# A change to a kernel

A Trainium2 kernel in raw Bass. Each change is traced through the code before it is run; then its result is given, and at the end why.

## The inputs

The reference program's inputs, by name, type and shape:

~~~text
x: float32 [1250, 1024]
src: int32 [20000]
dst: int32 [20000]
L0_gnn_ln_in_g: float32 [1024]
L0_gnn_ln_in_b: float32 [1024]
L0_gnn_W1: float32 [1024, 512]
L0_gnn_b1: float32 [512]
L0_gnn_W2: float32 [512, 256]
L0_gnn_b2: float32 [256]
L0_gnn_layer_Wa: float32 [3, 256, 256]
L0_gnn_layer_ba: float32 [3, 256]
L0_gnn_layer_Wb: float32 [3, 256, 256]
L0_gnn_layer_bb: float32 [3, 256]
L0_gnn_layer_ng: float32 [3, 256]
L0_gnn_layer_nb: float32 [3, 256]
L0_gnn_Wd1: float32 [256, 512]
L0_gnn_bd1: float32 [512]
L0_gnn_Wd2: float32 [512, 1024]
L0_gnn_bd2: float32 [1024]
L0_gnn_out_g: float32 [1024]
L0_gnn_out_b: float32 [1024]
L1_gnn_W_self0: float32 [1024, 1024]
L1_gnn_W_neigh0: float32 [1024, 1024]
L1_gnn_b0: float32 [1024]
L1_gnn_W_self1: float32 [1024, 1024]
L1_gnn_W_neigh1: float32 [1024, 1024]
L1_gnn_b1: float32 [1024]
~~~

## The kernel

This version passes the check below. Parts that the changes do not touch are left out, as marked.

~~~python
import concourse.bass as bass
from concourse import mybir
ALU = mybir.AluOpType
ACT = mybir.ActivationFunctionType
AX = mybir.AxisListType
F32 = mybir.dt.float32
F32R = mybir.dt.float32r
BF16 = mybir.dt.bfloat16
F16 = mybir.dt.float16
I32 = mybir.dt.int32
N, E = 1250, 20000
D, H, B, LAYERS = 1024, 512, 256, 3
NT = 125
T = N // NT
# ... lines 15 to 17 left out
KD, KH, KB = D // 128, H // 128, B // 128
CH = 418
NCH = -(-N // CH)
NW = CH * NCH
EPS = 1e-5
HALVES = ((0, 0), (0, 1), (1, 0))
def raw(ap):
    return ap.bitcast(F32)
class Map:
    def __init__(self, nc, start):
        self.nc, self.at = nc, start
    def __call__(self, name, shape, dt):
        size = 2 if dt in (BF16, F16) else 4
        for n in shape[1:]:
            size *= n
        t = self.nc.alloc_sbuf_tensor_at(name, list(shape), dt, offset=self.at)
        self.at += -(-size // 32) * 32
        return t
def newton_rstd(dve, done, count, rstd, var_eps, root, scratch):
    dve.reciprocal(rstd, root).then_inc(done, 1)
    dve.wait_ge(done, count + 1)
    dve.tensor_tensor(scratch, rstd, rstd, ALU.mult).then_inc(done, 1)
    dve.wait_ge(done, count + 2)
    dve.tensor_tensor(scratch, scratch, var_eps, ALU.mult).then_inc(done, 1)
    dve.wait_ge(done, count + 3)
    dve.tensor_scalar(scratch, scratch, -0.5, 1.5, ALU.mult, ALU.add).then_inc(done, 1)
    dve.wait_ge(done, count + 4)
    dve.tensor_tensor(rstd, rstd, scratch, ALU.mult).then_inc(done, 1)
    dve.wait_ge(done, count + 5)
def carry_waits(eng, carried):
    eng.sem_inc(carried, 1)
def norm_stats(dve, step, count, stats, mean_var, var_eps, var_ready, halves, carried):
    for h, half in enumerate(halves):
        dve.bn_stats(stats[:, h, :], half).then_inc(step, 1)
    dve.wait_ge(step, count + len(halves))
    carry_waits(dve, carried)
    dve.bn_aggr(mean_var, stats).then_inc(step, 1)
    dve.wait_ge(step, count + len(halves) + 1)
    dve.tensor_scalar(var_eps, mean_var[:, 1:2], EPS, None, ALU.add).then_inc(var_ready, 1)
def norm_shift(dve, shift, mean_var, rstd, norm_ready):
    dve.scalar_tensor_tensor(out=shift, in0=mean_var[:, 0:1], scalar=-1.0, in1=rstd,
                             op0=ALU.mult, op1=ALU.mult).then_inc(norm_ready, 1)
def graph_block(nc, block, sem, io, s):
# ... lines 61 to 68 left out
    var_ready, root_ready, norm_ready, dve_step = (sem("var_ready"), sem("root_ready"),
        sem("norm_ready"), sem("dve_step"))
# ... lines 71 to 77 left out
    at = Map(nc, s.wide_at)
# ... lines 79 to 86 left out
    at = Map(nc, hot_at)
# ... lines 88 to 90 left out
    at = Map(nc, s.stage_at)
# ... lines 92 to 100 left out
    var_eps, root, rstd, shift = [[at(f"{n}{u}", [128, 1], F32) for u in range(2)]
                                  for n in ("var_eps", "root", "rstd", "shift")]
    scratch = at("scratch", [128, 1], F32)
# ... lines 104 to 109 left out
    w_f32 = nc.alloc_sbuf_tensor_at("w_first", [128, 1024], F32, offset=s.turned_at + 1024)
# ... lines 111 to 118 left out
    def _(sp):
# ... lines 120 to 122 left out
        for to, name in ((iota[0:EC, :], "iota"), (s.ident[:, :], "ident"), (s.ln_gb[:, :, :], "ln_gb")):
# ... lines 124 to 126 left out
        for n in range(2):
            if n:
                sp.wait_ge(w_ready, n)
            sp.dma_start(w_f32[:, :], io["w_units"][n, :, :]).then_inc(w_in, 16)
        def send_turned(i, u):
# ... lines 132 to 135 left out
            sp.dma_start(raw(s.at_[0:NT, :, bass.ds(t * NT, NT)]), at_stage[u][0:NT, :, :]).then_inc(at_placed[u], 16)
        def send_eye(i, u):
            t = 2 * i + u
            sp.wait_ge(at_placed[u], 16 * i + 32)
            carry_waits(sp, s.carried)
# ... lines 141 to 154 left out
    def _(act):
        xt_view = [p[:, 0:4 * NT].rearrange("p (k n) -> p k n", k=4) for p in ps_x]
        at_view = [p[0:NT, 0:4 * NT].rearrange("p (k n) -> p k n", k=4) for p in ps_a]
        def take_root(t, u):
            act.wait_ge(var_ready, t + 1)
            act.activation(root[u][0:NT, :], var_eps[u][0:NT, :], ACT.Sqrt).then_inc(root_ready, 1)
        def norm_tile(i, u, last):
            t = 2 * i + u
            act.wait_ge(norm_ready, t + 1)
            act.wait_ge(x_in[u], 16 * i + 16)
            act.wait_ge(xhat_read, t + 1)
            act.activation(xhat[0:NT, :], x_rows[u][0:NT, :], ACT.Identity, bias=shift[u][0:NT, :],
                           scale=rstd[u][0:NT, :]).then_inc(xhat_ready, 1)
# ... lines 168 to 170 left out
        def read_counts(i, u):
            t = 2 * i + u
            act.wait_ge(counts_done, t + 1)
            for b, (c0, c1) in enumerate(COLS):
                act.activation(counts[u][0:NT, c0:c1], ps_counts[b][0:NT, 0:c1 - c0], ACT.Identity,
                               accum_out=deg_part[0:NT, b, bass.ds(t, 1)]).then_inc(counts_out, 1)
        def affine(i, u):
# ... lines 178 to 180 left out
            for k in range(KD):
                act.activation(xt_f32[:, k, :], xt_view[k // 4][:, k % 4, :], ACT.Identity,
                               bias=s.ln_gb[:, 1, k:k + 1], scale=s.ln_gb[:, 0, k:k + 1]).then_inc(xt_affine, 1)
# ... lines 184 to 192 left out
        for u in range(2):
            act.sem_inc(at_stored[u], 16)
            act.sem_inc(at_placed[u], 16)
# ... lines 196 to 204 left out
        def tile(i, u, load, ahead):
            t = 2 * i + u
            read_counts(i, u)
            norm_tile(i + u, 1 - u, not load)
            if ahead:
                take_root(t + 2, u)
            affine(i, u)
            stage_turned(i + u - 1, 1 - u)
# ... lines 213 to 224 left out
    def _(pool):
        pool.memset(zeros[0:EC, :], 0.0).then_inc(zeroed, 1)
        pool.memset(raw(s.at_[:, :, N:NW]), 0.0).then_inc(zeroed, 1)
        for hl in range(2):
            pool.memset(raw(s.xn[:, hl, :, N:NW]), 0.0).then_inc(zeroed, 1)
        for n in range(2):
            pool.wait_ge(w_in, 16 * (n + 1))
            pool.tensor_copy(s.wring[:, n, 0, :], w_f32[:, :]).then_inc(w_hi, 1)
# ... lines 233 to 235 left out
        def split(t):
            cols = bass.ds(t * NT, NT)
            pool.wait_ge(xt_affine, KD * (t + 2))
            pool.tensor_copy(s.xn[:, 0, :, cols], xt_f32[:, :, :]).then_inc(xt_hi, 1)
# ... lines 240 to 242 left out
        def add_eye(i, u):
# ... lines 244 to 246 left out
            pool.tensor_tensor(eye_block[u][0:NT, :], at_stage[u][0:NT, bass.ds(t, 1), :].rearrange("p a n -> p (a n)"),
                               s.ident[0:NT, 0:NT], ALU.add).then_inc(at_eye, 1)
        pool.sem_inc(xt_split, 1)
        for u in range(2):
            pool.sem_inc(eye_placed[u], 16)
        pool.sem_inc(at_eye, 2)
# ... lines 253 to 262 left out
    def _(dve):
# ... lines 264 to 268 left out
        def normalizer(t, u):
            dve.wait_ge(var_ready, t + 1)
            dve.wait_ge(root_ready, t + 1)
# ... lines 272 to 274 left out
        def hot(t):
            first, last, before = load_range(dve, t)
            with dve.Fori(first, last) as q:
                step = q + before
                slot = dve.snap(step & (RING - 1))
                dve.wait_ge(hot_free, step)
# ... lines 281 to 306 left out
        up, down, last, first, width, before = [row[0:1, j * T:(j + 1) * T] for j in range(6)]
# ... lines 308 to 310 left out
        dve.tensor_scalar(first, down, -1.0, float(Q), ALU.mult, ALU.add).then_inc(rng_step, 1)
# ... lines 312 to 315 left out
        dve.tensor_tensor(width, last, first, ALU.subtract).then_inc(rng_step, 1)
# ... lines 317 to 319 left out
        for t in range(1, T):
            dve.tensor_tensor(before[:, t:t + 1], before[:, t - 1:t], width[:, t - 1:t], ALU.add).then_inc(rng_step, 1)
            n += 1
            dve.wait_ge(rng_step, n)
        dve.tensor_copy(ranges_i[0:1, 0:T], first).then_inc(ranges, 1)
        dve.tensor_copy(ranges_i[0:1, T:2 * T], last).then_inc(ranges, 1)
        dve.scalar_tensor_tensor(out=ranges_i[0:1, 2 * T:3 * T], in0=before, scalar=float(Q), in1=first,
                                 op0=ALU.add, op1=ALU.subtract).then_inc(ranges, 1)
# ... lines 328 to 340 left out
        dve.tensor_tensor(s.deg[0:NT, :], deg_part[0:NT, 0, :], deg_part[0:NT, 1, :], ALU.add).then_inc(deg_step, 1)
        dve.wait_ge(deg_step, 1)
        dve.tensor_tensor(s.deg[0:NT, :], s.deg[0:NT, :], deg_part[0:NT, 2, :], ALU.add).then_inc(deg_step, 1)
# ... lines 344 to 346 left out
        dve.reciprocal(s.deg_inv[0:NT, :], s.deg[0:NT, :]).then_inc(deg_step, 1)
    @block.tensor
    def _(pe):
# ... lines 350 to 355 left out
        pe.sem_inc(hot_free, Q + RING - 1)
        pe.sem_inc(hot_ready, Q - 1)
        pe.sem_inc(xhat_read, 1)
        pe.sem_inc(xt_affine, KD)
        pe.sem_inc(at_out, 3)
# ... lines 361 to 363 left out
        def count(t):
            first, last, before = load_range(pe, t)
# ... lines 366 to 368 left out
            with pe.Fori(first, last) as q:
                step = q + before
                slot = pe.snap(step & (RING - 1))
                pe.wait_ge(hot_ready, step)
# ... lines 373 to 382 left out
        def turn_norm(t):
            pe.wait_ge(xhat_ready, t + 1)
            pe.wait_ge(xt_affine, KD * (t + 1))
# ... lines 386 to 410 left out
def encoder_block(nc, block, sem, io, s):
# ... lines 412 to 421 left out
    at = Map(nc, s.stage_at)
    w_f32 = at("w_f32", [128, 1024], F32)
# ... lines 424 to 432 left out
    at = Map(nc, s.xn_at)
# ... lines 434 to 449 left out
    GROUPS = ((0, EARLY), (EARLY, T))
# ... lines 451 to 461 left out
    def _(sp):
        sp.dma_start(s.biases[:, :], io["biases"]).then_inc(vec_in, 16)
        for i in range(LAYERS):
            sp.dma_start(bb_row[0:NT, i, :], io["bb"][i:i + 1, :].to_broadcast([NT, B])).then_inc(vec_in, 16)
        for n in range(2, UNITS):
            if n >= 3:
                sp.wait_ge(w_ready, n)
            sp.dma_start(w_f32[:, :], io["w_units"][n, :, :]).then_inc(w_in, 16)
# ... lines 470 to 474 left out
        sp.dma_start(w_f32[:, :], io["Wd2"][2 * 128:3 * 128, :]).then_inc(wd_in[2], 16)
# ... lines 476 to 478 left out
    def _(pool):
        def halves(n, slot):
            pool.wait_ge(w_in, 16 * (n + 1))
            carry_waits(pool, s.carried)
            pool.tensor_copy(s.wring[:, slot, 0, :], w_f32[:, :]).then_inc(w_hi, 1)
# ... lines 484 to 486 left out
        def layer(i, last):
# ... lines 488 to 494 left out
        pool.sem_inc(w_in, 32)
        pool.sem_inc(w_hi, 2)
        pool.sem_inc(w_ready, 2)
        pool.sem_inc(h_added, 2)
# ... lines 499 to 502 left out
        for k in range(KH):
            hi, lo = [s.w_self[:, h, k * D:(k + 1) * D] for h in range(2)]
            pool.wait_ge(wd_hi, k + 1)
            pool.tensor_tensor(lo, wd_f32[k % 3][:, :], raw(hi), ALU.subtract).then_inc(wd_ready, 1)
    @block.scalar
    def _(act):
        def relu(n, j, bias):
            act.wait_ge(z_mm, n + 1)
            act.wait_ge(z_split, n + 1)
            carry_waits(act, s.carried)
            act.activation(act_out[j % 2][:, :], ps_z[j % 2][:, 0:CH], ACT.Relu,
                           bias=s.biases[:, bass.ds(bias, 1)]).then_inc(z_out, 1)
# ... lines 515 to 520 left out
        def turned(i, t):
            act.wait_ge(t_mm, T * i + t + 1)
            act.wait_ge(h_added, T * i + t + 1)
            carry_waits(act, s.carried)
            for k in range(KB):
                act.activation(z_new[t % 2][:, k, :], ps_t[t % 2][:, k * NT:(k + 1) * NT], ACT.Relu,
                               bias=s.biases[:, bass.ds(NB + KB * i + k, 1)],
                               scale=s.biases[:, bass.ds(NG + KB * i + k, 1)]).then_inc(t_out, 1)
        def roots(i, group):
            lo, hi = GROUPS[group]
            act.wait_ge(b_var, 2 * i + group + 1)
            act.activation(b_rt[0:NT, lo:hi], b_ve[0:NT, lo:hi], ACT.Sqrt).then_inc(b_root, 1)
# ... lines 533 to 540 left out
        def wd2_high(k):
            hi = s.w_self[:, 0, k * D:(k + 1) * D]
            act.wait_ge(wd_in[k % 3], 16 * (k // 3 + 1))
            act.activation(hi, wd_f32[k % 3][:, :], ACT.Copy).then_inc(wd_hi, 1)
        def layer(i, last):
# ... lines 546 to 565 left out
        for j in range(ZC):
            act.wait_ge(z_mm, KH * NCH + j + 1)
            k, cols = chunk(j)
            act.activation(h_f32[:, k, cols], ps_z[j % 2][:, 0:CH], ACT.Identity,
                           bias=s.biases[:, B2 + k:B2 + k + 1]).then_inc(z_out, 1)
# ... lines 571 to 578 left out
    def _(dve):
        def split(n, dst_hi, dst_lo, src):
            dve.wait_ge(z_out, n + 1)
            dve.tensor_copy(dst_hi, src).then_inc(z_hi, 1)
            dve.wait_ge(z_hi, n + 1)
            dve.tensor_tensor(dst_lo, src, raw(dst_hi), ALU.subtract).then_inc(z_split, 1)
        def g_low(i, t):
            dve.wait_ge(g_hi, T * i + t + 1)
            dve.tensor_tensor(gn[0:NT, 1, t, :], ps_g[t % 4][0:NT, 0:B], raw(gn[0:NT, 0, t, :]),
                              ALU.subtract).then_inc(g_lo, 1)
        def h_low(i, t):
            dve.wait_ge(h_hi, T * i + t + 1)
            dve.tensor_tensor(ht[:, 1, :, nodes(t)], h_f32[:, :, nodes(t)], raw(ht[:, 0, :, nodes(t)]),
                              ALU.subtract).then_inc(h_ready, 1)
# ... lines 593 to 599 left out
        def variances(i, group):
            lo, hi = GROUPS[group]
            dve.wait_ge(b_stats, T * i + hi)
            carry_waits(dve, s.carried)
            for t in range(lo, hi):
                dve.bn_aggr(b_mv[0:NT, t, :], b_st[0:NT, t, :]).then_inc(b_step, 1)
            dve.wait_ge(b_step, (T + 10) * i + hi + 5 * group)
            dve.tensor_scalar(b_ve[0:NT, lo:hi], b_mv[0:NT, lo:hi, 1], EPS, None, ALU.add).then_inc(b_var, 1)
        def normalize(i, group):
            lo, hi = GROUPS[group]
            dve.wait_ge(b_var, 2 * i + group + 1)
            dve.wait_ge(b_root, 2 * i + group + 1)
            newton_rstd(dve, b_step, (T + 10) * i + hi + 5 * group, b_rs[0:NT, lo:hi], b_ve[0:NT, lo:hi],
                        b_rt[0:NT, lo:hi], b_scr[0:NT, lo:hi])
            for t in range(lo, hi):
                dve.tensor_scalar(zb[0:NT, t, :], zb[0:NT, t, :], b_mv[0:NT, t, 0:1], b_rs[0:NT, t:t + 1],
                                  ALU.subtract, ALU.mult).then_inc(b_norm, 1)
        def layer(i, last):
            for j in range(ZC):
                k, cols = chunk(j)
# ... lines 620 to 647 left out
        def split_wide(j):
            k, c = j % KH, j // KH
            hi, lo = [s.wide[:, hl, k, c * CH:(c + 1) * CH] for hl in range(2)]
            split(ZD + j, hi, lo, act_out[j % 2][:, :])
        dve.sem_inc(z_split, 2)
        dve.wait_ge(vec_in, 16 * (1 + LAYERS))
        for landed, count in s.turned_landed:
            dve.wait_ge(landed, count)
        with dve.Fori(0, KH // 2) as i:
            for j in range(2 * NCH):
                cols = bass.ds((j % NCH) * CH, CH)
                hi, lo = [s.wide[:, hl, bass.ds(2 * i + j // NCH, 1), cols] for hl in range(2)]
                hi, lo = [x.rearrange("p a n -> p (a n)") for x in (hi, lo)]
                split(2 * NCH * i + j, hi, lo, act_out[j % 2][:, :])
        for j in range(ZC):
            k, cols = chunk(j)
# ... lines 664 to 670 left out
    def _(pe):
# ... lines 672 to 689 left out
        def with_counts(i, j):
            m, cols = chunk(j)
# ... lines 692 to 707 left out
        def turn(i, lo, hi):
            for t in range(lo, hi):
# ... lines 710 to 716 left out
        def last_dense(c):
            wd1 = s.wring[:, SLOT[UNIT_WD1], :, :].rearrange("p h (k m) -> p h k m", k=KB)
            cols = slice(c * CH, (c + 1) * CH)
            pe.wait_ge(h_ready, T * (LAYERS - 1) + min(T, -(-(c + 1) * CH // NT)))
            for m in range(KH):
                j = KH * c + m
                pe.wait_ge(z_split, ZD + j + 1)
                mm = dense(ps_z[j % 2][:, 0:CH], lambda h, k: wd1[:, h, k, m * 128:(m + 1) * 128],
                           lambda h, k: ht[:, h, k, cols], KB)
                mm.then_inc(z_mm, 1)
        def layer(i, last):
# ... lines 728 to 744 left out
            pe.sem_inc(w_free, 1)
        with pe.Fori(0, KH // 2) as i:
            for u in range(2):
                w = s.wring[:, u, :, :].rearrange("p h (k m) -> p h k m", k=KD)
                pe.wait_ge(w_ready, 2 * i + u + 1)
                for c in range(NCH):
                    j = u * NCH + c
                    cols = slice(c * CH, (c + 1) * CH)
                    pe.wait_ge(z_split, 2 * NCH * i + j + 1)
                    mm = dense(ps_z[j % 2][:, 0:CH], lambda h, k: w[:, h, k, :], lambda h, k: s.xn[:, h, k, cols], KD)
                    mm.then_inc(z_mm, 1)
                pe.wait_ge(z_mm, 2 * NCH * i + (u + 1) * NCH)
                pe.sem_inc(w_free, 1)
# ... lines 758 to 761 left out
        for j in range(ZC):
            m, cols = chunk(j)
            if j >= 2:
                pe.wait_ge(z_out, done + j - 1)
            mm = dense(ps_z[j % 2][:, 0:CH], lambda h, k: w2[:, h, k, m * 128:(m + 1) * 128],
                       lambda h, k: s.wide[:, h, k, cols], KH)
            mm.then_inc(z_mm, 1)
        pe.wait_ge(z_mm, done + ZC)
        pe.sem_inc(w_free, 1)
        pe.wait_ge(w_ready, UNIT_WA + 1)
        for t in range(T):
            pe.wait_ge(z_split, done + 2 + KB * (((t + 1) * NT - 1) // CH + 1))
            if t >= 4:
                pe.wait_ge(g_lo, t - 3)
            g_tile(t, weights(SLOT[UNIT_WA], 0))
        pe.wait_ge(g_mm, T)
        pe.sem_inc(w_free, 1)
        for landed, count in s.turned_landed:
            pe.wait_ge(landed, count)
# ... lines 781 to 794 stand in the diff
    gain_row, bias_row = at("gain_row", [128, D], F32), at("bias_row", [128, D], F32)
    bd_f32 = at("bd_f32", [128, D], F32)
# ... lines 797 to 808 stand in the diff
        for u in range(2):
            sp.dma_start(xr[u][0:NT, :], io["x"][u * NT:(u + 1) * NT, :]).then_inc(x_in[u], 16)
        sp.dma_start(gain_row[0:NT, :], io["out_g"].to_broadcast([NT, D])).then_inc(row_in, 16)
# ... lines 812 to 818 stand in the diff
                t = 2 * i + u
                sp.wait_ge(xo_ready, t + 1)
# ... lines 821 to 941 stand in the diff
            for c in range(2):
                out = banks[2 * (t % 2) + c][0:NT, :]
                for h in range(2):
                    pe.matmul(out, ones[0:1, 0:NT], bd[0:1, h, 512 * c:512 * c + 512], start=(h == 0), stop=False)
                for k in range(KH):
                    for p, (a, b) in enumerate(HALVES):
                        mm = pe.matmul(out, s.wide[:, a, k, t * NT:(t + 1) * NT],
                                       s.w_self[:, b, k * D + 512 * c:k * D + 512 * c + 512],
# ... lines 950 to 957 stand in the diff
    a_in = [sem("a_in0"), sem("a_in1")]
    o_mm, o_biased, o_resid, o_done, o_relu = (sem("o_mm"), sem("o_biased"), sem("o_resid"),
        sem("o_done"), sem("o_relu"))
    o_out = [sem("o_out0"), sem("o_out1")]
    res_in = [sem("res_in0"), sem("res_in1")]
    w_in, w_hi, w_ready = [sem("sw_in0"), sem("sw_in1")], sem("sw_hi"), sem("sw_ready")
    f_step, f_var, f_root, f_norm, f_normed = sem("f_step"), sem("f_var"), sem("f_root"), sem("f_norm"), sem("f_normed")
    g = nc.alloc_sbuf_tensor_at("g_rows", [128, 2, T, 512], F32R, offset=s.g_at)
    at = Map(nc, s.late_at)
# ... lines 967 to 975 stand in the diff
    f_mv = at("f_mv", [128, 2], F32)
    f_ve, f_rt, f_sc = [at(f"f_{n}", [128, 1], F32) for n in ("ve", "rt", "sc")]
    f_rs, f_sh = [[at(f"f_{n}{u}", [128, 1], F32) for u in range(2)] for n in ("rs", "sh")]
    assert at.at <= nc.sbuf_usable_end, at.at
    ps_t, ps_g, ps_self, ps_a = s.banks[0:2], s.banks[2:4], s.banks[4:6], s.banks[6:8]
    HF = T // 2
    PHASES = [(l, hf, agg) for l in range(2) for hf in range(2) for agg in range(2)]
    def counted(phase):
# ... lines 984 to 991 stand in the diff
                src = io["x2_dram"] if l == 0 else io["h1_dram"]
# ... lines 993 to 1000 stand in the diff
                        sp.wait_ge(turned, l * T + t + 1)
                        sp.dma_start(rows[u][0:NT, :], src[bass.ds((t + 2) * NT, NT), :]).then_inc(rows_in[u], 16)
            if agg:
                with sp.Fori(0, HF) as i:
                    for u in range(2):
                        t = 2 * i + u
                        sp.wait_ge(o_mm, o0 + t + 1)
                        sp.dma_start(raw(a_st[u][0:NT, :, :]),
                                     io["at_dram"][bass.ds(t, 1), :, :, :].rearrange("a p k d -> p (a k) d"))\
                          .then_inc(a_in[u], 16)
                        if l == 1:
                            sp.wait_ge(o_out[u], 16 * (T + 1) + 16 * HF * hf + 16 * i)
                            sp.dma_start(res[u][0:NT, 0, :], io["x2_dram"][bass.ds(t * NT, NT), 512 * hf:512 * hf + 512])\
                              .then_inc(res_in[u], 16)
# ... lines 1015 to 1017 left out
    def _(pool):
        for phase, (l, hf, agg) in enumerate(PHASES):
            if phase == 0:
                continue
            w = io["w_self" if agg else "w_neigh"]
            to = s.w_self if agg else s.w_neigh
            for u in range(2):
                pool.dma_start(w_f32[u][:, :], w[l, hf, u]).then_inc(w_in[u], 16)
            if phase >= 2:
                pool.wait_ge(h_used, T * (phase - 1) + 2)
            for k in range(KD):
                u = k % 2
                c = KD * (phase - 1) + k
                hi, lo = [to[:, h, k * 512:(k + 1) * 512] for h in range(2)]
                pool.wait_ge(w_in[u], 16 * (c // 2 + 1))
                pool.tensor_copy(hi, w_f32[u][:, :]).then_inc(w_hi, 1)
                pool.wait_ge(w_hi, c + 1)
                pool.tensor_tensor(lo, w_f32[u][:, :], raw(hi), ALU.subtract).then_inc(w_ready, 1)
                pool.wait_ge(w_ready, c + 1)
                if k + 2 < KD:
                    pool.dma_start(w_f32[u][:, :], w[l, hf, k + 2]).then_inc(w_in[u], 16)
    def through(eng, phase, stage, tile):
# ... lines 1040 to 1042 left out
        with eng.Fori(0, HF - 1) as i:
# ... lines 1044 to 1052 left out
    def _(act):
        def stage(phase, i, u):
            n0, g0, o0 = counted(phase)
            t = 2 * i + u
            cols = bass.ds(t * NT, NT)
            if phase % 4 == 0:
                l = phase // 4
                act.wait_ge(turned, l * T + t + 1)
                carry_waits(act, s.carried)
                for b in range(2):
                    act.activation(ht[:, 4 * b:4 * b + 4, cols],
# ... lines 1064 to 1067 left out
            carry_waits(act, s.carried)
            act.activation(st[u][:, 0, :, :], ht[:, :, cols], ACT.Copy).then_inc(st_hi, 1)
        def tile(phase, i, u):
            l, hf, agg = PHASES[phase]
            n0, g0, o0 = counted(phase)
            t = 2 * i + u
            rows_t = bass.ds(t * NT, NT)
            if not agg:
                act.wait_ge(h_used, n0 + t + 3)
                carry_waits(act, s.carried)
                act.activation(g[0:NT, 0, bass.ds(t, 1), :].rearrange("p a n -> p (a n)"), ps_g[u][0:NT, :],
                               ACT.Copy).then_inc(g_hi, 1)
            elif l == 0:
                act.wait_ge(o_done, o0 + t + 3)
                act.activation(o[u][0:NT, :], o[u][0:NT, :], ACT.Relu).then_inc(o_relu, 1)
                act.wait_ge(o_relu, o0 + t + 1)
                act.dma_start(io["h1_dram"][rows_t, 512 * hf:512 * hf + 512], o[u][0:NT, :]).then_inc(o_out[u], 16)
            elif hf == 0:
                act.wait_ge(o_done, o0 + t + 3)
                act.dma_start(io["y_dram"][rows_t, :], o[u][0:NT, :]).then_inc(o_out[u], 16)
            else:
                act.wait_ge(f_var, t + 1)
                act.activation(f_rt[0:NT, :], f_ve[0:NT, :], ACT.Sqrt).then_inc(f_root, 1)
                act.wait_ge(f_norm, t + 1)
                for h, y in enumerate((res[u][0:NT, 1, :], o[u][0:NT, :])):
                    act.activation(rows[u][0:NT, 512 * h:512 * h + 512], y, ACT.Identity, bias=f_sh[u][0:NT, :],
                                   scale=f_rs[u][0:NT, :]).then_inc(f_normed, 1)
                act.wait_ge(f_normed, 2 * t + 2)
                act.dma_start(io["out"][rows_t, :], rows[u][0:NT, :]).then_inc(o_out[u], 16)
        act.wait_ge(bias_in, 32)
        for u in range(2):
            act.sem_inc(o_out[u], 16)
        act.sem_inc(ht_ready, 1)
# ... lines 1101 to 1105 left out
    def _(dve):
        def stage(phase, i, u):
# ... lines 1108 to 1110 left out
            dve.tensor_tensor(st[u][:, 1, :, :], ht[:, :, bass.ds(t * NT, NT)], raw(st[u][:, 0, :, :]),
                              ALU.subtract).then_inc(st_ready, 1)
        def tile(phase, i, u):
            l, hf, agg = PHASES[phase]
            n0, g0, o0 = counted(phase)
            t = 2 * i + u
            if not agg:
                hi, lo = [g[0:NT, h, bass.ds(t, 1), :].rearrange("p a n -> p (a n)") for h in range(2)]
                dve.wait_ge(g_hi, g0 + t + 1)
                dve.tensor_tensor(lo, ps_g[u][0:NT, :], raw(hi), ALU.subtract).then_inc(g_lo, 1)
                return
            dve.wait_ge(h_used, n0 + t + 3)
            dve.wait_ge(o_out[u], 16 * (HF * (o0 // T) + i) + 16)
            dve.tensor_tensor(o[u][0:NT, :], ps_self[u][0:NT, :], b_rows[0:NT, l, 512 * hf:512 * hf + 512],
                              ALU.add).then_inc(o_biased, 1)
            dve.wait_ge(o_biased, o0 + t + 1)
            if l == 1:
                n = HF * hf + (1 + hf) * i + (1 + hf)
                dve.wait_ge(res_in[u], 16 * n)
                dve.tensor_tensor(o[u][0:NT, :], o[u][0:NT, :], res[u][0:NT, 0, :], ALU.add).then_inc(o_resid, 1)
                dve.wait_ge(o_resid, T * hf + t + 1)
            dve.wait_ge(o_mm, o0 + t + 3)
            dve.scalar_tensor_tensor(out=o[u][0:NT, :], in0=ps_a[u][0:NT, :], scalar=s.deg_inv[0:NT, bass.ds(t, 1)],
                                     in1=o[u][0:NT, :], op0=ALU.mult, op1=ALU.add).then_inc(o_done, 1)
            if l == 1 and hf == 1:
                dve.wait_ge(o_done, o0 + t + 3)
                norm_stats(dve, f_step, 8 * t, f_st[0:NT, :, :], f_mv[0:NT, :], f_ve[0:NT, :], f_var,
                           [res[u][0:NT, 1, :], o[u][0:NT, :]], s.carried)
                dve.wait_ge(f_var, t + 1)
                dve.wait_ge(f_root, t + 1)
                newton_rstd(dve, f_step, 8 * t + 3, f_rs[u][0:NT, :], f_ve[0:NT, :], f_rt[0:NT, :], f_sc[0:NT, :])
                norm_shift(dve, f_sh[u][0:NT, :], f_mv[0:NT, :], f_rs[u][0:NT, :], f_norm)
        dve.sem_inc(g_lo, 2)
        dve.sem_inc(o_done, 2)
        dve.wait_ge(bias_in, 32)
# ... lines 1146 to 1148 left out
    def _(pe):
        def turn(l, i, u):
            t = 2 * i + u
            pe.wait_ge(rows_in[u], 16 * (HF * l + i) + 16)
            pe.wait_ge(ht_ready, 2 * (l * T + t) + 1)
            for k in range(KD):
                mm = pe.transpose(ps_t[k // 4][:, (k % 4) * NT:(k % 4 + 1) * NT],
                                  rows[u][0:NT, k * 128:(k + 1) * 128], s.ident[0:NT, 0:NT])
            mm.then_inc(turned, 1)
        def product(out, u, w):
            for k in range(KD):
                for p, (a, b) in enumerate(HALVES):
                    mm = pe.matmul(out, st[u][:, a, k, :], w[:, b, k * 512:(k + 1) * 512],
                                   start=(k == 0 and p == 0), stop=(k == KD - 1 and p == 2))
            return mm
        def tile(phase, i, u):
            l, hf, agg = PHASES[phase]
            n0, g0, o0 = counted(phase)
            t = 2 * i + u
            pe.wait_ge(st_ready, n0 + t + 1)
            if not agg:
                pe.wait_ge(g_lo, g0 + t + 1)
                product(ps_g[u][0:NT, :], u, s.w_neigh).then_inc(h_used, 1)
                return
            pe.wait_ge(o_done, o0 + t + 1)
            product(ps_self[u][0:NT, :], u, s.w_self).then_inc(h_used, 1)
            pe.wait_ge(g_lo, g0 + 2)
            pe.wait_ge(a_in[u], 16 * (HF * (o0 // T) + i) + 16)
            for k in range(T):
                for h in range(2):
                    mm = pe.matmul(ps_a[u][0:NT, :], a_st[u][0:NT, k, :], g[0:NT, h, k, :],
                                   start=(k == 0 and h == 0), stop=(k == T - 1 and h == 1))
            mm.then_inc(o_mm, 1)
# ... lines 1182 to 1184 left out
        pe.sem_inc(h_used, 2)
        pe.sem_inc(o_mm, 2)
        for phase in range(len(PHASES)):
            if phase > 0:
                pe.wait_ge(w_ready, KD * phase)
# ... lines 1190 to 1192 left out
def places(nc):
    s = Places()
    at = Map(nc, -(-nc.sbuf_base // 32) * 32)
    s.ident = at("ident", [128, 128], F32)
    s.deg_inv = at("deg_inv", [128, T], F32)
    s.deg = at("deg", [128, T], F32)
    s.ln_gb = at("ln_gb", [128, 2, KD], F32)
    s.biases = at("biases", [128, 4 + 2 + 3 * 2 * LAYERS + 4], F32)
    s.wide_at = at.at
    s.wide = at("wide", [128, 2, KH, NW], F32R)
    s.wide_end = s.at_at = at.at
    s.at_ = at("a_turned", [128, T, NW], F32R)
    s.xn_at = at.at
    s.xn = at("x_norm", [128, 2, KD, NW], F32R)
    s.ring_at = at.at
    s.wring = at("weight_slots", [128, 2, 2, 1024], F32R)
    s.stage_at = at.at
    s.g_at = s.wide_at
# ... lines 1211 to 1217 stand in the diff
def layout(inputs):
    import numpy as np
    a = {name: np.asarray(v) for name, v in inputs.items()}
    g = {name[len("L0_gnn_"):]: v for name, v in a.items() if name.startswith("L0_gnn_")}
    def cols(v):
        return v.reshape(-1, 128).T
    def pair(first, second):
        return np.stack([first, second]).reshape(2, KB, 128, B).transpose(2, 0, 1, 3).reshape(1, 128, 1024)
    empty = np.zeros((B, B), np.float32)
    out = {
        "x": a["x"],
        "src_t": a["src"].reshape(C, EC).T,
        "dst_t": a["dst"].reshape(C, EC).T,
        "pair_weights": np.broadcast_to(np.stack([np.arange(C) // 2 + 1, Q - np.arange(C) // 2])
# ... lines 1232 to 1234 left out
        "biases": np.concatenate([cols(g["b1"]), cols(g["b2"])] + [cols(g[n]) for n in
                                 ("layer_ba", "layer_ng", "layer_nb")] + [cols(g["bd1"])], 1),
        "bb": g["layer_bb"],
        "w_units": np.concatenate([
            g["W1"].reshape(KD, 128, KH, 128).transpose(2, 1, 0, 3).reshape(KH, 128, 1024),
# ... lines 1240 to 1245 left out
        "w_self": np.stack([a["L1_gnn_W_self0"], a["L1_gnn_W_self1"]]).reshape(2, KD, 128, 2, 512).transpose(0, 3, 1, 2, 4),
        "w_neigh": np.stack([a["L1_gnn_W_neigh0"], a["L1_gnn_W_neigh1"]]).reshape(2, KD, 128, 2, 512).transpose(0, 3, 1, 2, 4),
        "sage_b": np.stack([a["L1_gnn_b0"], a["L1_gnn_b1"]]),
        "ln_gb": np.stack([cols(g["ln_in_g"]), cols(g["ln_in_b"])], 1),
    }
    return {name: np.ascontiguousarray(v) for name, v in out.items()}
def program(nc, io):
    s = places(nc)
    for stage in (graph_block, encoder_block, decoder_block, sage_block):
        with nc.Block() as block:
            stage(nc, block, nc.alloc_semaphore, io, s)
def kernel(**inputs):
# ... lines 1258 to 1262 left out
    io = {name: nc.dram_tensor(name, a.shape, mybir.dt.from_np(a.dtype), kind="ExternalInput").ap()
          for name, a in arrays.items()}
    for name, shape in (("at_dram", (T, NT, T, NT)), ("x2_dram", (N, D)), ("h1_dram", (N, D)), ("y_dram", (N, 512))):
        io[name] = nc.dram_tensor(name, shape, F32, kind="Internal").ap()
    io["out"] = nc.dram_tensor("out", (N, D), F32, kind="ExternalOutput").ap()
# ... lines 1268 to 1270 left out
~~~

## The check

Each version is built for the chip and then run in the instruction-level simulator with its race detector on. The run must end, and the outputs must be finite and agree with the reference within bounds. A version can fail by a data race, a semaphore race, a deadlock, NaN or inf, wrong values, a read of memory that it has not written, or a refusal by the build. The simulator fills memory that was never written with NaN and refuses most reads of bytes that still belong to an earlier tile. The race detector takes semaphore waits and drains, with what follows from them, as order. Queue order serves between TensorE's matmuls and transposes, except in the row-tile case below; on another engine it does not order a compute instruction's write after an earlier compute instruction's read, whatever the distance. It also counts as data races, when nothing orders them, two engines on one PSUM bank and 32-partition quadrant, reads included; two matmuls from different row tiles of one tiling mode into one bank and quadrant; and two Pool instructions in which different Q7 cores both read or both write the same 16 partitions, the cores being counted from each operand's start partition. A wait on an engine's compute instruction covers its earlier compute instructions. Most reads of SBUF or PSUM bytes last written under another tensor's name are refused, padding included.

## Change 1, to the kernel above

~~~diff
--- before.py
+++ after.py
@@ -781,14 +781,12 @@
         over_layers(pe, layer)
 def decoder_block(nc, block, sem, io, s):
     x_in = [sem("dx_in0"), sem("dx_in1")]
-    row_in, bias_split, bias_hi, ones_set = sem("row_in"), sem("bias_split"), sem("bias_hi"), sem("ones_set")
-    y_mm, y_added, xo_ready, y_scaled, y2_added = (sem("y_mm"), sem("y_added"), sem("xo_ready"),
-        sem("y_scaled"), sem("y2_added"))
-    step = [sem("dec_step1"), sem("dec_step2")]
-    var_ready = [sem("dec_var1"), sem("dec_var2")]
-    root_ready = [sem("dec_root1"), sem("dec_root2")]
-    norm_ready = [sem("dec_norm1"), sem("dec_norm2")]
-    normed = [sem("dec_normed1"), sem("dec_normed2")]
+    row_in, bias_split, bias_hi, const_set = sem("row_in"), sem("bias_split"), sem("bias_hi"), sem("const_set")
+    y_mm, y_added, xo_ready, z1_ready, z2_ready = (sem("y_mm"), sem("y_added"), sem("xo_ready"),
+        sem("z1_ready"), sem("z2_ready"))
+    mean_ready, sq_ready, root_ready, rstd_step, rstd_ready = [[sem(f"dec_{n}{j}") for j in range(2)]
+        for n in ("mean_ready", "sq_ready", "root_ready", "rstd_step", "rstd_ready")]
+    shift_ready, x2_ready = sem("shift_ready"), sem("x2_ready")
     x2_out = [sem("x2_out0"), sem("x2_out1")]
     wn_in, wn_hi, wn_ready = [sem("wn_in0"), sem("wn_in1")], sem("wn_hi"), sem("wn_ready")
     at = Map(nc, s.late_at)
@@ -797,12 +795,30 @@
     bd = at("bd", [128, 2, D], F32R)
     ones = at("ones", [128, 128], F32R)
     ones_f32 = at("ones_f32", [128, 128], F32)
-    xr, xo, y, x2 = [[at(f"{n}{u}", [128, D], F32) for u in range(2)] for n in ("dec_x", "dec_xo", "dec_y", "dec_x2")]
-    small = [[{n: at(f"dec_{n}_{j}_{u}", [128, 2, 6] if n == "st" else [128, 2 if n == "mv" else 1], F32)
-               for n in ("st", "mv", "ve", "rt", "rs", "sh", "sc")} for u in range(2)] for j in range(2)]
+    eps = at("eps", [128, 1], F32)
+    xr, xo, y, z = [[at(f"{n}{u}", [128, D], F32) for u in range(2)]
+                    for n in ("dec_x", "dec_xo", "dec_y", "dec_z")]
+    squares = at("squares", [128, D], F32)
+    y_sum = [at(f"y_sum{u}", [128, 2], F32) for u in range(2)]
+    z_sum = [at(f"z_sum{u}", [128, 1], F32) for u in range(2)]
+    minus_mean, square_sum, var_eps, root, rstd, scratch = [
+        [[at(f"dec_{n}{j}{u}", [128, 1], F32) for u in range(2)] for j in range(2)]
+        for n in ("minus_mean", "square_sum", "var_eps", "root", "rstd", "scratch")]
+    shift = [at(f"dec_shift{u}", [128, 1], F32) for u in range(2)]
     w_f32 = [at(f"wn_f32_{u}", [128, 512], F32) for u in range(2)]
-    assert at.at <= nc.sbuf_usable_end
+    end = nc.sbuf_usable_end - nc.sbuf_usable_end % 32 - 2 * 4 * D
+    assert at.at <= end, at.at - end
+    at = Map(nc, end)
+    x2 = [at(f"dec_x2{u}", [128, D], F32) for u in range(2)]
     banks = s.banks
+    def by_pairs(eng, tile):
+        tile(0, 0, True)
+        tile(0, 1, False)
+        with eng.Fori(1, T // 2) as i:
+            for u in range(2):
+                tile(i, u, False)
+    def before(i, u):
+        return (i, 0) if u else (i - 1, 1)
     @block.sync
     def _(sp):
         sp.dma_start(bd_f32[0:1, :], io["bd2"]).then_inc(row_in, 16)
@@ -812,7 +828,7 @@
         sp.dma_start(bias_row[0:NT, :], io["out_b"].to_broadcast([NT, D])).then_inc(row_in, 16)
         def store(i, u):
             t = 2 * i + u
-            sp.wait_ge(normed[1], t + 3)
+            sp.wait_ge(x2_ready, t + 3)
             sp.dma_start(io["x2_dram"][bass.ds(t * NT, NT), :], x2[u][0:NT, :]).then_inc(x2_out[u], 16)
         with sp.Fori(0, T // 2 - 1) as i:
             for u in range(2):
@@ -821,121 +837,123 @@
                 sp.wait_ge(y_added, 2 * t + 2)
                 sp.dma_start(xr[u][0:NT, :], io["x"][bass.ds((t + 2) * NT, NT), :]).then_inc(x_in[u], 16)
                 store(i, u)
+        for layer in range(2):
+            sp.dma_start(s.sage_bias[0:NT, layer, :], io["sage_b"][layer:layer + 1, :].to_broadcast([NT, D]))\
+              .then_inc(s.bias_in, 16)
+        for u in range(2):
+            sp.wait_ge(x2_out[u], 48)
+            sp.dma_start(s.rows[u][0:NT, :], io["x2_dram"][u * NT:(u + 1) * NT, :]).then_inc(s.rows_in[u], 16)
         for u in range(2):
             store(T // 2 - 1, u)
-        for u in range(2):
-            sp.wait_ge(x2_out[u], 16 * (T // 2 + 1))
+        s.x2_landed = [(x2_out[u], 16 * (T // 2 + 1)) for u in range(2)]
     @block.gpsimd
     def _(pool):
-        pool.memset(ones_f32[:, :], 1.0).then_inc(ones_set, 1)
-        pool.wait_ge(ones_set, 1)
-        pool.tensor_copy(ones[:, :], ones_f32[:, :]).then_inc(ones_set, 1)
+        pool.memset(ones_f32[:, :], 1.0).then_inc(const_set, 1)
+        pool.memset(eps[:, :], EPS).then_inc(const_set, 1)
+        pool.wait_ge(const_set, 2)
+        pool.tensor_copy(ones[:, :], ones_f32[:, :]).then_inc(const_set, 1)
         for u in range(2):
             pool.dma_start(w_f32[u][:, :], io["w_neigh"][0, 0, u]).then_inc(wn_in[u], 16)
         pool.wait_ge(row_in, 48)
-        def x_plus_bias(i, u):
-            t = 2 * i + u
+        for t in range(T):
+            i, u = divmod(t, 2)
             pool.wait_ge(x_in[u], 16 * i + 16)
-            pool.wait_ge(y2_added, t + 1)
+            if t >= 2:
+                pool.wait_ge(z2_ready, t - 1)
             pool.tensor_tensor(xo[u][0:NT, :], xr[u][0:NT, :], bias_row[0:NT, :], ALU.add).then_inc(xo_ready, 1)
-        for i in range(T // 2):
-            for u in range(2):
-                x_plus_bias(i, u)
-                k = 2 * i + u
-                if k < KD:
-                    pool.wait_ge(wn_in[u], 16 * i + 16)
-                    hi, lo = [s.w_neigh[:, h, k * 512:(k + 1) * 512] for h in range(2)]
-                    pool.tensor_copy(hi, w_f32[u][:, :]).then_inc(wn_hi, 1)
-                    pool.wait_ge(wn_hi, k + 1)
-                    pool.tensor_tensor(lo, w_f32[u][:, :], raw(hi), ALU.subtract).then_inc(wn_ready, 1)
-                    if k + 2 < KD:
-                        pool.wait_ge(wn_ready, k + 1)
-                        pool.dma_start(w_f32[u][:, :], io["w_neigh"][0, 0, k + 2]).then_inc(wn_in[u], 16)
-    def pipeline(eng, tile):
-        tile(0, 0, None)
-        with eng.Fori(0, T // 2 - 1) as i:
-            tile(i, 1, (i, 0))
-            tile(i + 1, 0, (i, 1))
-        tile(T // 2 - 1, 1, (T // 2 - 1, 0))
-        tile(None, None, (T // 2 - 1, 1))
+            if t < KD:
+                pool.wait_ge(wn_in[u], 16 * i + 16)
+                hi, lo = [s.w_neigh[:, h, t * 512:(t + 1) * 512] for h in range(2)]
+                pool.tensor_copy(hi, w_f32[u][:, :]).then_inc(wn_hi, 1)
+                pool.wait_ge(wn_hi, t + 1)
+                pool.tensor_tensor(lo, w_f32[u][:, :], raw(hi), ALU.subtract).then_inc(wn_ready, 1)
+                if t + 2 < KD:
+                    pool.wait_ge(wn_ready, t + 1)
+                    pool.dma_start(w_f32[u][:, :], io["w_neigh"][0, 0, t + 2]).then_inc(wn_in[u], 16)
     @block.scalar
     def _(act):
-        def take_root(i, u, j):
-            m = small[j][u]
-            act.wait_ge(var_ready[j], 2 * i + u + 1)
-            act.activation(m["rt"][0:NT, :], m["ve"][0:NT, :], ACT.Sqrt).then_inc(root_ready[j], 1)
-        def normalize(i, u, j):
-            m = small[j][u]
-            act.wait_ge(norm_ready[j], 2 * i + u + 1)
-            if j == 1:
-                act.wait_ge(x2_out[u], 16 * i + 16)
-            act.activation((x2 if j else y)[u][0:NT, :], y[u][0:NT, :], ACT.Identity, bias=m["sh"][0:NT, :],
-                           scale=m["rs"][0:NT, :]).then_inc(normed[j], 1)
-        def tile(i, u, prev):
-            if i is not None:
-                take_root(i, u, 0)
-            if prev:
-                take_root(*prev, 1)
-            if i is not None:
-                normalize(i, u, 0)
-            if prev:
-                normalize(*prev, 1)
+        def deviations(i, u, j):
+            t = 2 * i + u
+            act.wait_ge(mean_ready[j], t + 1)
+            act.activation(squares[0:NT, :], (z if j else y)[u][0:NT, :], ACT.Square,
+                           bias=minus_mean[j][u][0:NT, :], accum_out=square_sum[j][u][0:NT, :]).then_inc(sq_ready[j], 1)
+            act.wait_ge(sq_ready[j], t + 1)
+            act.activation(root[j][u][0:NT, :], square_sum[j][u][0:NT, :], ACT.Sqrt, bias=eps[0:NT, :],
+                           scale=1.0 / D).then_inc(root_ready[j], 1)
+        def normalize(i, u):
+            act.wait_ge(shift_ready, 2 * i + u + 1)
+            act.wait_ge(x2_out[u], 16 * i + 16)
+            act.activation(x2[u][0:NT, :], z[u][0:NT, :], ACT.Identity, bias=shift[u][0:NT, :],
+                           scale=rstd[1][u][0:NT, :]).then_inc(x2_ready, 1)
+        def tile(i, u, first):
+            deviations(i, u, 0)
+            if not first:
+                normalize(*before(i, u))
+            deviations(i, u, 1)
         for u in range(2):
             act.sem_inc(x2_out[u], 16)
-        act.sem_inc(normed[1], 2)
-        pipeline(act, tile)
+        act.wait_ge(const_set, 2)
+        by_pairs(act, tile)
+        normalize(T // 2 - 1, 1)
     @block.vector
     def _(dve):
-        def norm_args(u, j):
-            return [small[j][u][n][0:NT] for n in ("st", "mv", "ve")]
-        def add_delta(i, u):
+        def rstds(i, u, j):
+            t = 2 * i + u
+            ve, rs, sc = var_eps[j][u][0:NT, :], rstd[j][u][0:NT, :], scratch[j][u][0:NT, :]
+            dve.wait_ge(sq_ready[j], t + 1)
+            dve.tensor_scalar(ve, square_sum[j][u][0:NT, :], 1.0 / D, EPS, ALU.mult, ALU.add).then_inc(rstd_step[j], 1)
+            dve.wait_ge(root_ready[j], t + 1)
+            dve.reciprocal(rs, root[j][u][0:NT, :]).then_inc(rstd_step[j], 1)
+            dve.wait_ge(rstd_step[j], 4 * t + 2)
+            dve.scalar_tensor_tensor(out=sc, in0=rs, scalar=ve, in1=rs, op0=ALU.mult, op1=ALU.mult)\
+               .then_inc(rstd_step[j], 1)
+            dve.wait_ge(rstd_step[j], 4 * t + 3)
+            dve.tensor_scalar(sc, sc, -0.5, 1.5, ALU.mult, ALU.add).then_inc(rstd_step[j], 1)
+            dve.wait_ge(rstd_step[j], 4 * t + 4)
+            dve.tensor_tensor(rs, rs, sc, ALU.mult).then_inc(rstd_ready[j], 1)
+            dve.wait_ge(rstd_ready[j], t + 1)
+        def second_rstd(i, u):
+            rstds(i, u, 1)
+            dve.tensor_tensor(shift[u][0:NT, :], minus_mean[1][u][0:NT, :], rstd[1][u][0:NT, :], ALU.mult)\
+               .then_inc(shift_ready, 1)
+        def tile(i, u, first):
             t = 2 * i + u
             dve.wait_ge(y_mm, t + 1)
             dve.wait_ge(x_in[u], 16 * i + 16)
-            dve.wait_ge(normed[1], t + 1)
             for c in range(2):
                 cols = slice(512 * c, 512 * c + 512)
-                dve.tensor_tensor(y[u][0:NT, cols], banks[2 * u + c][0:NT, :], xr[u][0:NT, cols], ALU.add)\
-                   .then_inc(y_added, 1)
+                dve.scalar_tensor_tensor(out=y[u][0:NT, cols], in0=banks[2 * u + c][0:NT, :], scalar=1.0,
+                                         in1=xr[u][0:NT, cols], op0=ALU.mult, op1=ALU.add,
+                                         accum_out=y_sum[u][0:NT, c:c + 1]).then_inc(y_added, 1)
             dve.wait_ge(y_added, 2 * t + 2)
-            norm_stats(dve, step[0], 8 * t, *norm_args(u, 0), var_ready[0],
-                       [y[u][0:NT, 512 * c:512 * c + 512] for c in range(2)], s.carried)
-        def add_x(i, u):
-            t = 2 * i + u
-            dve.wait_ge(normed[0], t + 1)
-            dve.tensor_tensor(y[u][0:NT, :], y[u][0:NT, :], gain_row[0:NT, :], ALU.mult).then_inc(y_scaled, 1)
-            dve.wait_ge(y_scaled, t + 1)
+            dve.tensor_scalar(minus_mean[0][u][0:NT, :], y_sum[u][0:NT, 0:1], y_sum[u][0:NT, 1:2], -1.0 / D,
+                              ALU.add, ALU.mult).then_inc(mean_ready[0], 1)
+            if not first:
+                second_rstd(*before(i, u))
+            dve.wait_ge(mean_ready[0], t + 1)
+            dve.wait_ge(x2_ready, t + 1)
+            dve.scalar_tensor_tensor(out=z[u][0:NT, :], in0=y[u][0:NT, :], scalar=minus_mean[0][u][0:NT, :],
+                                     in1=gain_row[0:NT, :], op0=ALU.add, op1=ALU.mult).then_inc(z1_ready, 1)
+            rstds(i, u, 0)
+            dve.wait_ge(z1_ready, t + 1)
             dve.wait_ge(xo_ready, t + 1)
-            dve.tensor_tensor(y[u][0:NT, :], y[u][0:NT, :], xo[u][0:NT, :], ALU.add).then_inc(y2_added, 1)
-            dve.wait_ge(y2_added, t + 3)
-            norm_stats(dve, step[1], 8 * t, *norm_args(u, 1), var_ready[1],
-                       [y[u][0:NT, 512 * c:512 * c + 512] for c in range(2)], s.carried)
-        def shifts(i, u, j):
-            m = small[j][u]
-            t = 2 * i + u
-            dve.wait_ge(var_ready[j], t + 1)
-            dve.wait_ge(root_ready[j], t + 1)
-            newton_rstd(dve, step[j], 8 * t + 3, m["rs"][0:NT, :], m["ve"][0:NT, :], m["rt"][0:NT, :], m["sc"][0:NT, :])
-            norm_shift(dve, m["sh"][0:NT, :], m["mv"][0:NT, :], m["rs"][0:NT, :], norm_ready[j])
-        def tile(i, u, prev):
-            if i is not None:
-                add_delta(i, u)
-            if prev:
-                add_x(*prev)
-            if i is not None:
-                shifts(i, u, 0)
-            if prev:
-                shifts(*prev, 1)
-        dve.sem_inc(y2_added, 2)
+            dve.scalar_tensor_tensor(out=z[u][0:NT, :], in0=z[u][0:NT, :], scalar=rstd[0][u][0:NT, :],
+                                     in1=xo[u][0:NT, :], op0=ALU.mult, op1=ALU.add,
+                                     accum_out=z_sum[u][0:NT, :]).then_inc(z2_ready, 1)
+            dve.wait_ge(z2_ready, t + 1)
+            dve.tensor_scalar(minus_mean[1][u][0:NT, :], z_sum[u][0:NT, :], -1.0 / D, None, ALU.mult)\
+               .then_inc(mean_ready[1], 1)
+        dve.sem_inc(x2_ready, 2)
         dve.wait_ge(row_in, 48)
         dve.tensor_copy(bd[0:1, 0, :], bd_f32[0:1, :]).then_inc(bias_hi, 1)
         dve.wait_ge(bias_hi, 1)
         dve.tensor_tensor(bd[0:1, 1, :], bd_f32[0:1, :], raw(bd[0:1, 0, :]), ALU.subtract).then_inc(bias_split, 1)
-        pipeline(dve, tile)
+        by_pairs(dve, tile)
+        second_rstd(T // 2 - 1, 1)
     @block.tensor
     def _(pe):
         pe.wait_ge(bias_split, 1)
-        pe.wait_ge(ones_set, 2)
+        pe.wait_ge(const_set, 3)
         for t in range(T):
             if t >= 2:
                 pe.wait_ge(y_added, 2 * (t - 1))
@@ -950,8 +968,7 @@
                                        start=False, stop=(k == KH - 1 and p == 2))
             mm.then_inc(y_mm, 1)
 def sage_block(nc, block, sem, io, s):
-    rows_in = [sem("rows_in0"), sem("rows_in1")]
-    bias_in = sem("bias_in")
+    rows_in, bias_in, rows, b_rows = s.rows_in, s.bias_in, s.rows, s.sage_bias
     turned, ht_ready, st_hi, st_ready, h_used = (sem("turned"), sem("ht_ready"), sem("st_hi"),
         sem("st_ready"), sem("h_used"))
     g_hi, g_lo = sem("sg_hi"), sem("sg_lo")
@@ -967,9 +984,7 @@
     ht = at("h_turned", [128, KD, N], F32)
     st = [at(f"h_stage{u}", [128, 2, KD, NT], F32R) for u in range(2)]
     a_st = [at(f"a_stage{u}", [128, T, NT], F32R) for u in range(2)]
-    rows = [at(f"h_rows{u}", [128, D], F32) for u in range(2)]
     w_f32 = [at(f"w_stage{u}", [128, 512], F32) for u in range(2)]
-    b_rows = at("sage_bias", [128, 2, D], F32)
     o = [at(f"o{u}", [128, 512], F32) for u in range(2)]
     res = [at(f"res{u}", [128, 2, 512], F32) for u in range(2)]
     f_st = at("f_st", [128, 2, 6], F32)
@@ -984,8 +999,8 @@
         return T * phase, T * ((phase + 1) // 2), T * (phase // 2)
     @block.sync
     def _(sp):
-        sp.dma_start(b_rows[0:NT, 0, :], io["sage_b"][0:1, :].to_broadcast([NT, D])).then_inc(bias_in, 16)
-        sp.dma_start(b_rows[0:NT, 1, :], io["sage_b"][1:2, :].to_broadcast([NT, D])).then_inc(bias_in, 16)
+        for landed, count in s.x2_landed:
+            sp.wait_ge(landed, count)
         for phase, (l, hf, agg) in enumerate(PHASES):
             n0, g0, o0 = counted(phase)
             if not agg and hf == 0:
@@ -993,8 +1008,8 @@
                 if l == 1:
                     for u in range(2):
                         sp.wait_ge(o_out[u], 16 * (T + 1))
-                for u in range(2):
-                    sp.dma_start(rows[u][0:NT, :], src[u * NT:(u + 1) * NT, :]).then_inc(rows_in[u], 16)
+                    for u in range(2):
+                        sp.dma_start(rows[u][0:NT, :], src[u * NT:(u + 1) * NT, :]).then_inc(rows_in[u], 16)
                 with sp.Fori(0, HF - 1) as i:
                     for u in range(2):
                         t = 2 * i + u
@@ -1211,7 +1226,11 @@
     at = Map(nc, s.wide_at + 2 * T * 512 * 4)
     s.w_self = at("w_self", [128, 2, KD * 512], F32R)
     s.w_neigh = at("w_neigh", [128, 2, KD * 512], F32R)
+    s.rows = [at(f"h_rows{u}", [128, D], F32) for u in range(2)]
+    s.sage_bias = at("sage_bias", [128, 2, D], F32)
     s.late_at = at.at
+    s.rows_in = [nc.alloc_semaphore(f"rows_in{u}") for u in range(2)]
+    s.bias_in = nc.alloc_semaphore("bias_in")
     s.carried = nc.alloc_semaphore("carried")
     s.banks = [nc.alloc_psum_tensor(f"bank{b}", [128, 512], F32) for b in range(8)]
     return s
~~~

### Trace

1. Hunks in order.
 - Semaphores: `ones_set` becomes `const_set`. The step, var, norm and normed semaphores give way to `mean_ready`, `sq_ready`, `root_ready`, `rstd_step`, `rstd_ready` (two each), plus `z1_ready`, `z2_ready`, `shift_ready`, `x2_ready`.
 - Tiles: `eps`, `z`, `squares`, sums and small [128,1] tiles are new. `x2` moves to the top of SBUF. `by_pairs` and `before` are new.
 - SP: `store` waits on `x2_ready`. The `sage_bias` and first `s.rows` loads move into this block, and the final landing waits go to `s.x2_landed`.
 - Pool: adds the eps memset and is fully unrolled, gated by `z2_ready`.
 - ACT: Square with accumulator, Sqrt, and one normalize.
 - DVE: fused adds with accumulators and a Newton step.
 - PE: waits `const_set` 3.
 - Sage: takes rows, bias and semaphores from `s`, and waits `x2_landed`.
 - `places`: `rows` and `sage_bias` come before `late_at`.

2. Space. NW = 3*418 = 1254. Relative to `wide_at`: `w_self` starts at 40960, `w_neigh` at 73728, `rows` at 106496, `sage_bias` at 114688, and `late_at` is 122880. The decoder adds 16384 (gain, bias rows and `bd`), 4096 (`bd_f32`), 1024 (ones), 32 (eps), 32768, 4096 (squares), 64+64, 24*32 = 768, 64 and 4096. The gain and bias rows are 8192 and `bd` is 8192, so the sum is 63456 and the end is 186336. The fixed tiles before `wide_at` are 512+64+64+64+128 = 832, so the end is 187168 plus base. The Trainium skill gives about 208 KiB usable; less 8192 that is near 204800, so the assert holds by far more than 5 KiB.

3. Can sage overwrite `x2` while the last stores still read it? Sage from `late_at`: 40000+16000+10048+4096+4096+8192+320 = 82752. It ends at `wide_at`+205632, the same total as before the move, since rows and bias only changed place. Its own assert puts that end at or below `sbuf_usable_end`. `x2` starts at most 8192+31 bytes below that limit, and `res` starts 8512 bytes below sage's end, so `x2` can only meet `res` and the `f_` tiles. `res` loads come from SP after its `wait_ge(landed, count)`. The `f_` tiles are written in phase 7, behind `o_mm`, which needs `a_in` from SP DMAs issued after the same waits. Early Pool loads hit only `w_f32`, below `res`. No overlap in time.

4. Does the early rows load read `x2_dram` too soon? `x2_out[u]` starts at 16; `store(0,u)` makes 32 and `store(1,u)` makes 48. Shared completions in flight are the danger the Trainium skill's DMA page describes: one DMA's partial counts filling another's wait. Here `store(i,u)` needs `x2_ready` 2i+u+3, and that normalize waited `x2_out[u]` at 16i+16, so store i-1 has fully landed before store i is issued. The value 48 therefore proves stores 0 and 1. Rows u*NT are store 0's. The last value is 16+5*16 = 96 = 16*(5+1), matching `x2_landed`, and SP waits for it before any load from (t+2)*NT.

5. Rows and bias in sage: `turn` waits `rows_in[u]` at 16 for l=0, i=0, met by the decoder's load. The Fori adds four loads to reach 80, and l=1 first needs 96, supplied by the loads now indented under `if l == 1`. `bias_in` reaches 32 from two DMAs. The rows bytes hold nothing else in the decoder, and encoder use lies behind the block boundary.

6. ACT against DVE, deadlock. Tile 0: DVE raises `mean_ready[0]`=1 and waits for `x2_ready` 1 (preset 2). It writes z and waits `sq_ready[0]` 1, which ACT gives, then raises `mean_ready[1]`=1. ACT then runs deviations j=1. Tile 1: DVE raises `mean_ready[0]`=2, and `second_rstd(0,0)` waits `sq_ready[1]` 1, given in ACT tile 0. `shift_ready`=1 lets `normalize(0,0)` run after deviations(1,0). Tile 5 (i=2,u=1): `before` gives (2,0); DVE needs `x2_ready` 6 = 2+4, tiles 0 to 3, and ACT normalized tile 3 in its tile 4. After the loop, tile 9's rstd, normalize and store follow. SP issues the load of t+2 before storing t, and storing t needs only tile t+1 loaded. It proceeds.

7. `rstd_step` per tile: ve, reciprocal, product, affine make 4; the waits 4t+2, 4t+3, 4t+4 match. The final multiply goes to `rstd_ready` and is waited for. Every same-engine read-after-write here has its wait.

8. Write-after-read on DVE, where queue order does not serve.
 - y[u] at t: ACT Square t-2 is covered by `sq_ready[0]`, and DVE's z1 read by `z1_ready`.
 - z[u] at t: normalize t-2 is covered by `x2_ready` t+1.
 - shift[u], rstd[1][u] and minus_mean[1][u]: DVE never waits `shift_ready` itself. But normalize(t-2) waited for it, and DVE waits for `x2_ready`, so the shift multiply's reads are complete before the rewrite.
 - z_sum[u]: its reader increments `mean_ready[1]`, which ACT waits for before the `sq_ready[1]` that DVE awaits in `second_rstd`.
 - y_sum: `mean_ready[0]` is waited for before z1.

9. ACT's own hazards. `squares` is rewritten only after `wait_ge(sq_ready[j], t + 1)`. `square_sum` at t against the Sqrt read at t-2: DVE waited `root_ready[j]` before the later `mean_ready[j]`, so it is ordered. `root` is read by the reciprocal two tiles earlier, likewise. x2[u] against the store: `x2_out[u]` 16i+16.

10. Pool and PE. xo[u] is rewritten after `z2_ready` t-1, which is tile t-2. Both memsets start at partition 0, and `const_set` 2 orders the copy. ACT reads `eps` after 2, PE reads `ones` after 3. `wn` counts: t=7 waits 16*3+16 = 64, four loads per slot. PE reuses banks after `y_added` 2(t-1), so PE and DVE never share a bank at once.

11. Semaphore races: `x2_ready` is preset by DVE, and ACT's increments follow DVE's `shift_ready`, so they are ordered. The `x2_out` preset by ACT precedes any store through `x2_ready`.

12. Operands and values. DVE reads one PSUM tensor plus SBUF, all starting at partition 0. Scalars are fp32 [P,1] or immediates. z = (y-mean)*gain, then z*rstd + x + bias: the old result reordered. The variance is the sum of squared deviations over D in fp32. Both accumulated adds have op1 add, so the accumulator is a sum under either reading. `carry_waits` is dropped along with `norm_stats`; the printed code has many waits without it.

13. Weighing. No fault is found. The riskiest access is the x2 store left in flight across the block with `x2` at the top of SBUF; it is closed by `sp.wait_ge(landed, count)` together with the placement, by which `x2` can only meet `res` and the `f_` tiles. Next is the unwaited `shift_ready` on DVE, closed by `dve.wait_ge(x2_ready, t + 1)`. Residual doubt lies in left-out lines and the total semaphore count. The forecast is a pass.

Verdict before the run: it passes the check (chance of passing: 86 in 100).

### Result

The version passed the check.

## Why change 1 passed

A near version failed with a data race:

~~~text
RaceCondition: Single-core race (core 0)
WRITE(h_stage1_4917) without proper synchronization with prior op READ(dec_x20_4125) that updates x2_out0 to 96, but this WRITE only waited on x2_out0 >= 80. The prior op is SDMA packets on HWDGE queue of SP (qSPDynamicHW) engines 0,1,2,3,4 (#81 on engine 0).
Prior Instruction I-4233 :  SP DMACopy wait:S[x2_ready]>=11 out=[dt.float32@x2_dram_set+1024000:[[1024, 125], [1, 1024]]] in=[dt.float32@dec_x20_4125_set:[[1024, 125], [1, 1024]]] queue=qSPDynamicHW mode=Copy oob_is_err=True cce_op=AluOpType.bypass single_packet=False ant_dge_precooked=True  update:S[x2_out0]+=16
[cut]
~~~

From that version to this one:

~~~diff
--- before.py
+++ after.py
@@ -797,6 +797,6 @@
     ones_f32 = at("ones_f32", [128, 128], F32)
     eps = at("eps", [128, 1], F32)
-    xr, xo, y, z, x2 = [[at(f"{n}{u}", [128, D], F32) for u in range(2)]
-                        for n in ("dec_x", "dec_xo", "dec_y", "dec_z", "dec_x2")]
+    xr, xo, y, z = [[at(f"{n}{u}", [128, D], F32) for u in range(2)]
+                    for n in ("dec_x", "dec_xo", "dec_y", "dec_z")]
     squares = at("squares", [128, D], F32)
     y_sum = [at(f"y_sum{u}", [128, 2], F32) for u in range(2)]
@@ -807,5 +807,8 @@
     shift = [at(f"dec_shift{u}", [128, 1], F32) for u in range(2)]
     w_f32 = [at(f"wn_f32_{u}", [128, 512], F32) for u in range(2)]
-    assert at.at <= nc.sbuf_usable_end, at.at - nc.sbuf_usable_end
+    end = nc.sbuf_usable_end - nc.sbuf_usable_end % 32 - 2 * 4 * D
+    assert at.at <= end, at.at - end
+    at = Map(nc, end)
+    x2 = [at(f"dec_x2{u}", [128, D], F32) for u in range(2)]
     banks = s.banks
     def by_pairs(eng, tile):
~~~

The riskiest place is the last pair of `x2` stores. SP's end-of-decoder wait is gone, so they can still be reading `x2` when the sage block starts.

The near version placed `dec_x20` right after `dec_z`, at bytes 54304 to 58400 past `late_at`. Sage puts `h_stage1` at 48000 to 56000 past the same point, so the two share 54304 to 56000. That matches the message: the write to `h_stage1` had waited only for `x2_out0 >= 80`, while the last store raises it to 96. The 80 is likely the `16 * i + 16` wait of ACT's normalize at i=4. Sage's staging follows `turned`, which needs only early rows loads, and SP's wait for 96 does not hold ACT back.

Here `at = Map(nc, end)` puts `x2` in the top 8192 bytes, up to 31 bytes lower. Sage's `res` starts 8512 bytes below sage's end, so staging, `a_stage`, `w_stage` and `o` all lie below `x2`. Only `res` and the `f_` tiles can meet it, and they come after SP's `sp.wait_ge(landed, count)`.

The deciding rule comes from the message: a wait for a DMA's full completion count frees its source for overwriting, and a wait for a lower count does not. The DMA page likewise says that only the full increment means completion.

On a chip. No chip run of this version is shown, and a pass in the simulator leaves that open.

The trace in hindsight. The forecast was right. Step 3 decided it: it placed sage's tiles against `x2` and found that only `res` and the `f_` tiles can meet it, both behind SP's landing waits. Step 4 found the final count of 96, the value in the message. Step 5's claim that encoder use of the rows bytes "lies behind the block boundary" rests partly on left-out encoder lines. The pass settles, for the simulator, the doubts of step 13 about left-out lines and the number of semaphores.

To carry over. When a DMA's completion wait moves into a later block, lay that block's tiles over the DMA's source in bytes and check that every overlapping write, on whichever engine, follows the full count.
